# Graph network layers: edge attention, propagation, graph attention, tensor-product messages

A Trainium2 kernel in raw Bass, and a series of changes to it. Each change is traced through the code, then its result is given.

The kernel runs twelve stages in turn on 3125 nodes in 25 tiles of 128 and 53125 edges padded to 104 groups of 512. `node_tables` takes node tiles through a transpose and matmuls, two buffers deep, and stores the resulting rows to DRAM tables. `softmax_edges` gathers those rows per edge, keeps a running segment maximum by scans, sums messages with selection matmuls, and in the attention stage also adds edge weights into the matrix `d.A`, which `propagate` then applies ten times. `tensor_edges` sums tensor-product messages, and `finish_layer` ends each layer with a residual sum and normalisation. Each engine runs its own instruction stream, and within a stage only explicit semaphore counts order one engine, or one DMA, after another.

## The inputs

The reference program's inputs, by name, type and shape:

~~~text
x: float32 [3125, 128]
src: int32 [53125]
dst: int32 [53125]
edge_attr_9: float32 [53125, 9]
edge_weight: float32 [53125]
L0_gnn_W_in: float32 [128, 128]
L0_gnn_b_in: float32 [128]
L0_gnn_Wq: float32 [128, 128]
L0_gnn_bq: float32 [128]
L0_gnn_Wk: float32 [128, 128]
L0_gnn_bk: float32 [128]
L0_gnn_Wv: float32 [128, 128]
L0_gnn_bv: float32 [128]
L2_gnn_W: float32 [128, 128]
L2_gnn_att_src: float32 [4, 32]
L2_gnn_att_dst: float32 [4, 32]
L2_gnn_bias: float32 [128]
L2_gnn_gamma: float32 [128]
L2_gnn_beta: float32 [128]
L3_gnn_w0: float32 [32, 1, 32]
L3_gnn_w1: float32 [32, 1, 32]
L3_gnn_w2: float32 [32, 1, 32]
L3_gnn_w3: float32 [32, 1, 32]
L3_gnn_w4: float32 [32, 1, 32]
~~~

## The kernel

This version passes the check below. Parts that the changes do not touch are left out, as marked.

~~~python
import numpy as np
import concourse.bass as bass
from concourse import mybir
from contextlib import ExitStack
F32 = mybir.dt.float32
I32 = mybir.dt.int32
ALU = mybir.AluOpType
ACT = mybir.ActivationFunctionType
AX = mybir.AxisListType.X
P = 128
N = 3125
E = 53125
D = 128
G = 4
GE = G * P
NG = 2 * -(-E // (2 * GE))
EP = NG * GE
TN = -(-N // P)
NC = TN * P
TW = TN + 1
NP = TW * P
PAD_DST = NC - 1
MASK = 1.0e30
TRASH = NC * NC
EPS = 1.0e-5
STEPS = 10
ALPHA = 0.1
class Stage:
    def __init__(self, nc, name):
        self.nc, self.name, self.stack = nc, name, ExitStack()
    def __enter__(self):
        return self
    def __exit__(self, *error):
        return self.stack.__exit__(*error)
    def sb(self, name, shape, dtype=F32):
        return self.stack.enter_context(self.nc.sbuf_tensor(f"{self.name}_{name}", shape, dtype))
    def ps(self, name, shape):
        size = int(np.prod(shape[1:]))
        bank = self.stack.enter_context(self.nc.psum_tensor(f"{self.name}_{name}", [P, -(-size // 512) * 512], F32))
        dims = " ".join(f"d{k}" for k in range(1, len(shape)))
        sizes = {f"d{k}": shape[k] for k in range(2, len(shape))}
        return bank[0:shape[0], 0:size].rearrange(f"p ({dims}) -> p {dims}", **sizes)
    def sem(self, name):
        return self.stack.enter_context(self.nc.semaphore(f"{self.name}_{name}"))
    def block(self):
        return self.stack.enter_context(self.nc.Block())
def bc(ap, axis, n):
    shape = list(ap.shape)
    return ap.unsqueeze(axis).to_broadcast(shape[:axis] + [n] + shape[axis:])
def prepare(nc, d, c):
    with Stage(nc, "prep") as s:
# ... lines 52 to 65 left out
        def _(sp):
            sp.dma_start(cur[:], d.dst[1:EP + 1].rearrange("(p c) -> p c", p=P)).then_inc(loaded, 16)
            sp.dma_start(prv[:], d.dst[0:EP].rearrange("(p c) -> p c", p=P)).then_inc(loaded, 16)
            sp.dma_start(src[:], d.src.rearrange("(p c) -> p c", p=P)).then_inc(loaded, 16)
            sp.dma_start(c.bases[:], d.bases).then_inc(loaded, 16)
            sp.dma_start(c.x[:], d.x.rearrange("(t p) f -> p t f", p=P)).then_inc(loaded, 16)
            sp.wait_ge(zeroed, 2)
            for t in range(TN):
                rows = d.A[t * P * NC:(t + 1) * P * NC].rearrange("(p r) -> p r", p=P)
                sp.dma_start(rows, zeros[:]).then_inc(stored, 16)
            sp.dma_start(d.A[TRASH:TRASH + P].rearrange("(p r) -> p r", p=P), zeros[:, 0:1]).then_inc(stored, 16)
            sp.dma_start(d.brk[EP:EP + 1].rearrange("(p r) -> p r", p=1), end[:]).then_inc(stored, 16)
            sp.wait_ge(brk_ready, 1)
            sp.dma_start(d.brk[0:EP].rearrange("(p c) -> p c", p=P), brk[:]).then_inc(stored, 16)
            sp.wait_ge(key_ready, 1)
            sp.dma_start(d.key.rearrange("(p c) -> p c", p=P), key[:]).then_inc(stored, 16)
            sp.wait_ge(loaded, 80)
            sp.wait_ge(stored, 16 * (TN + 4))
        @block.gpsimd
        def _(pool):
            nc.gpsimd.memset(c.ident[:], 1.0).then_inc(ones, 1)
            nc.gpsimd.memset(c.lower[:], 1.0).then_inc(ones, 1)
            nc.gpsimd.iota(iota_i[:], pattern=[[1, P]], base=0, channel_multiplier=0).then_inc(iotas, 1)
            nc.gpsimd.iota(pid_i[:], pattern=[[0, 1]], base=0, channel_multiplier=1).then_inc(iotas, 1)
            pool.wait_ge(ones, 2)
            nc.gpsimd.affine_select(out=c.ident[:], in_=c.ident[:], compare_op=ALU.is_equal, fill=0.0,
                                    base=0, pattern=[[-1, P]], channel_multiplier=1).then_inc(made, 1)
            nc.gpsimd.affine_select(out=c.lower[:], in_=c.lower[:], compare_op=ALU.is_gt, fill=0.0,
                                    base=0, pattern=[[-1, P]], channel_multiplier=1).then_inc(made, 1)
            pool.wait_ge(made, 2)
        @block.vector
        def _(dve):
            nc.vector.memset(zeros[:], 0.0).then_inc(zeroed, 1)
            nc.vector.memset(end[:], -MASK).then_inc(zeroed, 1)
            dve.wait_ge(iotas, 2)
            nc.vector.tensor_copy(c.iota[:], iota_i[:]).then_inc(moved, 1)
            nc.vector.tensor_copy(c.pid[:], pid_i[:]).then_inc(moved, 1)
            dve.wait_ge(loaded, 80)
            nc.vector.tensor_tensor(brk[:], prv[:], cur[:], ALU.subtract).then_inc(moved, 1)
            dve.wait_ge(moved, 3)
            nc.vector.tensor_scalar(c.trash[:], c.pid[:], float(TRASH), None, ALU.add).then_inc(moved, 1)
            nc.vector.tensor_scalar(brk[:], brk[:], MASK, None, ALU.mult).then_inc(brk_ready, 1)
            nc.vector.scalar_tensor_tensor(key[:], cur[:], float(NC), src[:], ALU.mult,
                                           ALU.add).then_inc(key_ready, 1)
            dve.wait_ge(moved, 4)
def node_tables(nc, c, s, loads, fix, w_row, stores, hidden=None, b_row=None):
# ... lines 112 to 125 left out
    def _(sp):
        sp.wait_ge(cleared, 1)
        for tile, source in loads:
            sp.dma_start(tile, source).then_inc(loaded, 16)
        with sp.Fori(0, TW // 2) as i:
            for b in range(2):
                sp.wait_ge(rows_ready, i * 2 + (b + 1))
                for table, a, z in stores:
                    sp.dma_start(table[bass.ds((i * 2 + b) * P, P), :], rows[b][:, a:z]).then_inc(stored[b], 16)
        for b in range(2):
            sp.wait_ge(stored[b], 16 * len(stores) * (TW // 2 + 1))
    @block.vector
    def _(dve):
        count = [0]
        def chain(instruction):
            count[0] += 1
            instruction.then_inc(chained, 1)
            dve.wait_ge(chained, count[0])
        fix.clear(chain)
        dve.sem_inc(cleared, 1)
        dve.wait_ge(loaded, 16 * len(loads))
        fix.finish(chain)
        dve.sem_inc(weights, 1)
        for b in range(2):
            dve.sem_inc(stored[b], 16 * len(stores))
        with dve.Fori(0, TW // 2) as i:
            for b in range(2):
                t = i * 2 + b
                dve.wait_ge(transposed, t)
                nc.vector.tensor_copy(xs[b][:], c.x[:, bass.ds(t, 1), :]).then_inc(staged, 1)
                dve.wait_ge(multiplied, t + 1)
                dve.wait_ge(stored[b], (i + 1) * (16 * len(stores)))
                if b_row is None:
                    nc.vector.tensor_copy(rows[b][:], p_rows[b][:]).then_inc(rows_ready, 1)
                else:
                    nc.vector.tensor_tensor(rows[b][:], p_rows[b][:], b_row[:], ALU.add).then_inc(rows_ready, 1)
    @block.scalar
    def _(act):
        act.wait_ge(weights, 1)
        with act.Fori(0, TW // 2) as i:
            for b in range(2):
                act.wait_ge(transposed, i * 2 + (b + 1))
                nc.scalar.copy(xt[b][:], p_xt[b][:]).then_inc(xt_ready, 1)
                if hidden:
                    act.wait_ge(hid, i * 2 + (b + 1))
                    nc.scalar.activation(ht[b][:], p_ht[b][:], ACT.Identity, bias=hidden[1][:]).then_inc(ht_ready, 1)
    @block.tensor
    def _(pe):
        pe.wait_ge(weights, 1)
        with pe.Fori(0, TW // 2) as i:
            for b in range(2):
                t = i * 2 + b
                pe.wait_ge(staged, t + 1)
                nc.tensor.transpose(p_xt[b][:], xs[b][:], c.ident[:]).then_inc(transposed, 1)
                pe.wait_ge(xt_ready, t + 1)
                if hidden:
                    nc.tensor.matmul(p_ht[b][:], hidden[0][:], xt[b][:], start=True, stop=True).then_inc(hid, 1)
                    pe.wait_ge(ht_ready, t + 1)
                nc.tensor.matmul(p_rows[b][:], (ht if hidden else xt)[b][:], w_row[:], start=True,
                                 stop=True).then_inc(multiplied, 1)
class Fix:
    def __init__(self, clear, finish):
        self.clear, self.finish = clear, finish
def attention_tables(nc, d, c):
    with Stage(nc, "qkv") as s:
        w_in = s.sb("w_in", [P, D])
        b_in = s.sb("b_in", [P, 1])
        w_qkv = s.sb("w_qkv", [P, 3 * D])
        b_qkv = s.sb("b_qkv", [P, 3 * D])
# ... lines 195 to 197 left out
        def finish(chain):
            chain(nc.vector.tensor_scalar(w_qkv[:, 0:D], w_qkv[:, 0:D], 0.25, None, ALU.mult))
            chain(nc.vector.tensor_scalar(b_qkv[:, 0:D], b_qkv[:, 0:D], 0.25, None, ALU.mult))
        node_tables(nc, c, s, loads, Fix(lambda chain: None, finish), w_qkv,
                    [(d.q_rows, 0, D), (d.kv_rows, D, 3 * D)], (w_in, b_in), b_qkv)
def gat_tables(nc, d, c):
    H, HD = 4, 32
# ... lines 205 to 213 left out
        def clear(chain):
            chain(nc.vector.memset(b0[:], 0.0))
            chain(nc.vector.tensor_copy(heads[:, 0:D], c.ident[:]))
            chain(nc.vector.memset(heads[:, D:], 0.0))
        node_tables(nc, c, s, loads, Fix(clear, lambda chain: None), heads,
                    [(d.xw_rows, 0, D + H), (d.dst_rows, D + H, D + 2 * H)], (w, b0))
U = 32
TPW = D + 7 * U
# ... lines 222 to 233 left out
        def clear(chain):
            chain(nc.vector.memset(w[:], 0.0))
            chain(nc.vector.memset(v2[:], 0.0))
# ... lines 237 to 244 left out
def softmax_edges(nc, d, c, name, H, window, table, V0, acc, scatter):
    dots = H == 8
    WD, TD, HD = window.shape[1], table.shape[1], D // H
    with Stage(nc, name) as s:
# ... lines 249 to 274 left out
        p_sum = s.ps("p_sum", [P, G, 2, P])
        if scatter:
            key_row = [s.sb(f"key_row{b}", [P, GE]) for b in two]
            wcol = [s.sb(f"wcol{b}", [P, G]) for b in two]
            key = s.sb("key", [P, G])
            same = s.sb("same", [P, G, P])
            repeats = s.sb("repeats", [P, G])
            first = s.sb("first", [P, G])
            to_f = s.sb("to_f", [P, G])
            to = [s.sb(f"to{b}", [P, G], I32) for b in two]
            add = [s.sb(f"add{b}", [P, G]) for b in two]
            p_add = s.ps("p_add", [P, G])
            same_ready, added, targets, added_up = (
                s.sem(n) for n in ("same_ready", "added", "targets", "added_up"))
        ready = [s.sem(f"ready{b}") for b in two]
        gathered = [s.sem(f"gathered{b}") for b in two]
        (offsets, messages, done, picked, expanded, scored, flipped, topped, lowered, exped, weighed, summed, vec, spread_ready,
         awayed) = (s.sem(n) for n in ("offsets", "messages", "done", "picked", "expanded", "scored", "flipped", "topped", "lowered",
                                       "exped", "weighed", "summed", "vec", "spread_ready", "awayed"))
        LOADS = (3 + G + (2 if scatter else 0)) * 16
        VEC = 3 + G + (1 if dots else 5) + (G + 4 if scatter else 0)
        pattern = "p t (d h) -> p t d h" if dots else "p t (h d) -> p t h d"
        block = s.block()
        @block.sync
        def _(sp):
            with sp.Fori(0, NG // 2) as i:
                for b in two:
                    g = i * 2 + b
                    sp.wait_ge(done, g + 1)
                    sp.dma_start(cols[b][:], d.cols[bass.ds(g, 1), :, :]).then_inc(ready[b], 16)
                    sp.dma_start(dst_row[b][:], bc(d.dst[bass.ds(g * GE + 1, GE)], 0, P)).then_inc(ready[b], 16)
                    sp.dma_start(brk_row[b][:], bc(d.brk[bass.ds(g * GE, GE + 1)], 0, H)).then_inc(ready[b], 16)
                    if scatter:
                        sp.dma_start(key_row[b][:], bc(d.key[bass.ds(g * GE, GE)], 0, P)).then_inc(ready[b], 16)
                        sp.dma_start(wcol[b][:], d.wcol[bass.ds(g, 1), :, :]).then_inc(ready[b], 16)
                    for t in range(G):
                        base = sp.value_load(c.bases[0:1, bass.ds(g * G + t, 1)], min_val=0, max_val=NC - 1)
                        sp.dma_start(win[b][:, t, :], window[bass.ds(base, P), :]).then_inc(ready[b], 16)
        @block.gpsimd
        def _(pool):
            with pool.Fori(0, NG // 2) as i:
                for b in two:
                    g = i * 2 + b
                    pool.wait_ge(ready[b], (i + 1) * LOADS)
                    for t in range(G):
                        pool.indirect_dma_start(
                            gat[b][:, t, :], None, table,
                            bass.IndirectOffsetOnAxis(ap=cols[b][:, t:t + 1], axis=0)).then_inc(gathered[b], 16)
                    if scatter:
                        pool.wait_ge(targets, (g + 1) * 2)
                        for t in range(G):
                            pool.wait_ge(added_up, (g * G + t) * 16)
                            pool.indirect_dma_start(
                                d.A.rearrange("(n o) -> n o", o=1),
                                bass.IndirectOffsetOnAxis(ap=to[b][:, t:t + 1], axis=0),
                                add[b][:, t:t + 1], None, compute_op=ALU.add).then_inc(added_up, 16)
            if scatter:
                pool.wait_ge(added_up, NG * G * 16)
        @block.scalar
        def _(act):
            with act.Fori(0, NG // 2) as i:
                for b in two:
                    g = i * 2 + b
                    act.wait_ge(offsets, (g + 1) * 2)
                    act.wait_ge(ready[b], (i + 1) * LOADS)
                    for t in range(G):
                        nc.scalar.activation(away[:, 0, t * P:(t + 1) * P], dst_row[b][:, t * P:(t + 1) * P], ACT.Abs,
                                             bias=off[b][:, 1, t:t + 1]).then_inc(awayed, 1)
                        nc.scalar.activation(away[:, 1, t * P:(t + 1) * P], c.iota[:], ACT.Abs,
                                             bias=off[b][:, 0, t:t + 1]).then_inc(awayed, 1)
                    act.wait_ge(awayed, (g + 1) * 2 * G)
                    nc.scalar.activation(pick_t[b][:], away[:, 0, :].rearrange("p (t e) -> p t e", t=G), ACT.Relu,
                                         scale=-1.0, bias=1.0).then_inc(picked, 1)
                    if dots:
                        nc.scalar.activation(pick[b][:], away[:, 1, :].rearrange("p (t e) -> p t e", t=G), ACT.Relu,
                                             scale=-1.0, bias=1.0).then_inc(picked, 1)
                    else:
                        for t in range(G):
                            last = nc.scalar.activation(pick[b][:, t, :], away[:, 1, t * P:(t + 1) * P], ACT.Relu,
                                                        scale=count[b][:, 1, t:t + 1], bias=count[b][:, 0, t:t + 1])
                        last.then_inc(picked, 1)
                    act.wait_ge(picked, (g + 1) * 2)
                    act.wait_ge(topped, g + 1)
                    nc.scalar.activation(decay[:], step_up[:], ACT.Exp, scale=-1.0).then_inc(exped, 1)
                    act.wait_ge(lowered, g + 1)
                    nc.scalar.activation(
                        prob[:].rearrange(pattern, h=H), bc(less[:], 2, HD) if dots else bc(less[:], 3, HD),
                        ACT.Exp).then_inc(exped, 1)
        @block.vector
        def _(dve):
# ... lines 365 to 368 left out
            else:
                view, like = spread[:].rearrange("h (k d) -> h k d", k=H), bc(heads, 2, HD)
            nc.vector.tensor_copy(view, like).then_inc(spread_ready, 1)
            nc.vector.memset(top[1][:], -MASK).then_inc(spread_ready, 1)
            nc.vector.memset(acc[:], 0.0).then_inc(spread_ready, 1)
            dve.wait_ge(spread_ready, 3)
            with dve.Fori(0, NG // 2) as i:
                for b in two:
                    g = i * 2 + b
                    n = [0]
                    def step(instruction, wait=True):
                        n[0] += 1
                        instruction.then_inc(vec, 1)
                        if wait:
                            dve.wait_ge(vec, g * VEC + n[0])
                    src, dst, base, after = (cols[b][:, k * G:(k + 1) * G] for k in range(4))
                    dve.wait_ge(ready[b], (i + 1) * LOADS)
                    if not dots:
                        step(nc.vector.tensor_tensor(count[b][:, 1, :], after, dst, ALU.not_equal))
                        step(nc.vector.tensor_scalar(count[b][:, 0, :], count[b][:, 1, :], 1.0, None, ALU.add))
                        step(nc.vector.tensor_scalar(count[b][:, 1, :], count[b][:, 0, :], -1.0, None, ALU.mult))
                    nc.vector.tensor_tensor(off[b][:, 0, :], base, dst, ALU.subtract).then_inc(offsets, 1)
                    nc.vector.tensor_scalar(off[b][:, 1, :], base, c.pid[:], -1.0, ALU.add,
                                            ALU.mult).then_inc(offsets, 1)
                    dve.wait_ge(gathered[b], (i + 1) * G * 16)
                    if scatter:
# ... lines 395 to 405 left out
                        dve.wait_ge(added, g + 1)
                        nc.vector.tensor_tensor(add[b][:], p_add[:], wcol[b][:], ALU.add).then_inc(targets, 1)
                    dve.wait_ge(expanded, g + 1)
                    if dots:
                        step(nc.vector.tensor_tensor(prod[:], p_exp[:], gat[b][:, :, 0:D], ALU.mult))
                        nc.vector.tensor_reduce(score[b][:], prod[:].rearrange("p t (d h) -> p t h d", h=H), AX,
                                                ALU.add).then_inc(scored, 1)
                    else:
                        step(nc.vector.tensor_tensor(prod[:, :, 0:H], p_exp[:], gat[b][:, :, D:D + H], ALU.add))
                        step(nc.vector.tensor_scalar(prod[:, :, H:2 * H], prod[:, :, 0:H], 0.2, None, ALU.mult))
                        nc.vector.tensor_tensor(score[b][:], prod[:, :, 0:H], prod[:, :, H:2 * H],
                                                ALU.max).then_inc(scored, 1)
                    dve.wait_ge(flipped, g + 1)
                    step(nc.vector.tensor_tensor_scan(run[:], brk_row[b][:, 0:GE], p_score[:],
                                                      top[1 - b][:, GE - 1:GE], ALU.add, ALU.max))
                    step(nc.vector.tensor_tensor_scan(top[b][:, ::-1], brk_row[b][:, GE:0:-1], run[:, ::-1],
                                                      -MASK, ALU.add, ALU.max))
                    nc.vector.tensor_scalar(step_up[:], top[b][:, 0:1], top[1 - b][:, GE - 1:GE], 0.0,
                                            ALU.subtract, ALU.max).then_inc(topped, 1)
                    dve.wait_ge(weighed, 2 * g + 1)
                    nc.vector.tensor_tensor(less[:], score[b][:],
                                            p_top[:],
                                            ALU.subtract).then_inc(lowered, 1)
                    dve.wait_ge(exped, 2 * g + 2)
                    nc.vector.tensor_tensor(msg[:], gat[b][:, :, V0:V0 + D], prob[:], ALU.mult).then_inc(messages, 1)
                    dve.wait_ge(weighed, 2 * g + 2)
                    step(nc.vector.tensor_copy(decay_f[:], p_decay[:]))
                    dve.wait_ge(summed, g + 1)
                    for t in range(G):
                        base = dve.value_load(c.bases[0:1, bass.ds(g * G + t, 1)], min_val=0, max_val=NC - 1)
# ... lines 436 to 442 left out
                        else:
                            instruction.then_inc(done, 1)
                            dve.wait_ge(done, g + 3)
                    assert n[0] == VEC
        @block.tensor
        def _(pe):
            pe.wait_ge(spread_ready, 3)
            with pe.Fori(0, NG // 2) as i:
                for b in two:
                    g = i * 2 + b
                    pe.wait_ge(ready[b], (i + 1) * LOADS)
                    pe.wait_ge(picked, g * 2 + 1)
                    for t in range(G):
                        last = nc.tensor.matmul(p_exp[:, t, :], pick_t[b][:, t, :], win[b][:, t, :],
                                                start=True, stop=True)
                    last.then_inc(expanded, 1)
                    if scatter:
                        pe.wait_ge(same_ready, g + 1)
                        for t in range(G):
                            last = nc.tensor.matmul(p_add[:, t:t + 1], same[:, t, :], wcol[b][:, t:t + 1],
                                                    start=True, stop=True)
                        last.then_inc(added, 1)
                    pe.wait_ge(scored, g + 1)
                    for t in range(G):
                        last = nc.tensor.transpose(p_score[:, t * P:(t + 1) * P], score[b][:, t, :], c.ident[:])
                    last.then_inc(flipped, 1)
                    pe.wait_ge(topped, g + 1)
                    for t in range(G):
                        last = nc.tensor.transpose(p_top[:, t, :], top[b][:, t * P:(t + 1) * P],
                                                   c.ident[0:H, 0:H])
                    last.then_inc(weighed, 1)
                    pe.wait_ge(exped, 2 * g + 1)
                    nc.tensor.matmul(p_decay[:], spread[:], decay[:], start=True,
                                     stop=True).then_inc(weighed, 1)
                    pe.wait_ge(picked, g * 2 + 2)
                    pe.wait_ge(messages, g + 1)
                    for t in range(G):
                        nc.tensor.matmul(p_sum[:, t, 0, :], msg[:, t, :], pick[b][:, t, :], start=True, stop=True)
                        last = nc.tensor.matmul(p_sum[:, t, 1, :], prob[:, t, :], pick[b][:, t, :],
                                                start=True, stop=True)
                    last.then_inc(summed, 1)
def finish_layer(nc, d, c, name, divide=None, inner=None, out=None):
    with Stage(nc, name) as s:
        y = s.sb("y", [P, TN, D])
        sq = s.sb("sq", [P, TN, D])
# ... lines 488 to 497 left out
        def _(sp):
            if inner:
                for k in range(3):
                    sp.dma_start(rows[:, k, :], bc(inner[k], 0, P)).then_inc(loaded, 16)
            if out is not None:
                sp.wait_ge(ended, 1)
                whole = N // P
                sp.dma_start(out[0:whole * P, :].rearrange("(t p) f -> p t f", p=P),
                             c.x[:, 0:whole, :]).then_inc(stored, 16)
                sp.dma_start(out[whole * P:N, :], c.x[0:N - whole * P, whole, :]).then_inc(stored, 16)
                sp.wait_ge(stored, 32)
        @block.tensor
        def _(pe):
            pe.wait_ge(quotient, 1)
            for q, (a, z) in enumerate(quads):
                for t in range(a, z):
                    last = nc.tensor.transpose(p_t[q][:, t - a, :], c.acc[:, 0, t * P:(t + 1) * P], c.ident[:])
                last.then_inc(flipped, 1)
        @block.scalar
        def _(act):
            var = stats[:, 1, :]
            for k in range(2 if inner else 1):
                act.wait_ge(asked, k + 1)
                nc.scalar.activation(stats[:, 2, :], var, ACT.Sqrt).then_inc(rooted, 1)
        @block.vector
        def _(dve):
            count = [0]
            def chain(instruction):
                count[0] += 1
                instruction.then_inc(chained, 1)
                dve.wait_ge(chained, count[0])
            norms = [0]
            def layernorm():
                mean, var, std = (stats[:, k, :] for k in range(3))
                chain(nc.vector.tensor_reduce(mean, y[:], AX, ALU.add))
                chain(nc.vector.tensor_scalar(mean, mean, 1.0 / D, None, ALU.mult))
                chain(nc.vector.tensor_tensor(y[:], y[:], bc(mean, 2, D), ALU.subtract))
                chain(nc.vector.tensor_tensor(sq[:], y[:], y[:], ALU.mult))
                chain(nc.vector.tensor_reduce(var, sq[:], AX, ALU.add))
                nc.vector.tensor_scalar(var, var, 1.0 / D, EPS, ALU.mult, ALU.add).then_inc(asked, 1)
                norms[0] += 1
                dve.wait_ge(rooted, norms[0])
                chain(nc.vector.reciprocal(std, std))
                chain(nc.vector.tensor_tensor(y[:], y[:], bc(std, 2, D), ALU.mult))
            if divide is not None:
                chain(nc.vector.tensor_scalar(den, den, divide, 1.0e-30, ALU.add, ALU.max))
                chain(nc.vector.reciprocal(den, den))
                chain(nc.vector.tensor_tensor(yt, yt, den, ALU.mult))
            dve.sem_inc(quotient, 1)
            if inner:
                dve.wait_ge(loaded, 48)
            bias, gamma, beta = (bc(rows[:, k, :], 1, TN) for k in range(3))
            for q, (a, z) in enumerate(quads):
                dve.wait_ge(flipped, q + 1)
                other = bias[:, a:z, :] if inner else x[:, a:z, :]
                chain(nc.vector.tensor_tensor(y[:, a:z, :], p_t[q][:, 0:z - a, :], other, ALU.add))
            if inner:
                layernorm()
                chain(nc.vector.tensor_tensor(y[:], y[:], gamma, ALU.mult))
                chain(nc.vector.tensor_tensor(y[:], y[:], beta, ALU.add))
                chain(nc.vector.tensor_tensor(y[:], y[:], x, ALU.add))
            layernorm()
            chain(nc.vector.tensor_copy(x, y[:]))
            dve.sem_inc(ended, 1)
def propagate(nc, d, c):
    RING, KEEP = 4, 5
    CH = 512
    chunks = [(k, min(k + CH, NC)) for k in range(0, NC, CH)]
    assert (TN - KEEP) % RING == 0
    with Stage(nc, "prop") as s:
# ... lines 568 to 582 left out
        A = d.A[0:NC * NC].rearrange("(k p r) -> k p r", k=TN, p=P)
        @block.sync
        def _(sp):
            for k in range(KEEP):
                sp.dma_start(kept[:, k, :], A[k]).then_inc(kept_in, 16)
            for k in range(RING):
                sp.sem_inc(used[k], 1)
            with sp.Fori(0, STEPS) as i:
                for k in range(KEEP, TN):
                    slot, turn = (k - KEEP) % RING, (k - KEEP) // RING
                    sp.wait_ge(used[slot], i * turns + (turn + 1))
                    sp.dma_start(ring[slot][:], A[k]).then_inc(landed[slot], 16)
        @block.tensor
        def _(pe):
            for q, (a, z) in enumerate(quads):
                if q:
                    pe.wait_ge(x01_ready, q)
                for t in range(a, z):
                    last = nc.tensor.transpose(p_t[:, t - a, :], c.x[:, t, :], c.ident[:])
                last.then_inc(x_flipped, 1)
            pe.wait_ge(h_ready, len(quads))
            pe.wait_ge(x01_ready, len(quads))
            pe.wait_ge(kept_in, 16 * KEEP)
            with pe.Fori(0, STEPS) as i:
                for k in range(TN):
                    if k >= KEEP:
                        slot, turn = (k - KEEP) % RING, (k - KEEP) // RING
                        pe.wait_ge(landed[slot], (i * turns + (turn + 1)) * 16)
                    rows = kept[:, k, :] if k < KEEP else ring[slot][:]
                    for n, (a, z) in enumerate(chunks):
                        last = nc.tensor.matmul(p_h[:, a:z], h[:, k, :], rows[:, a:z], start=k == 0,
                                                stop=k == TN - 1)
                        if k == TN - 1:
                            last.then_inc(block_done, 1)
                    if KEEP <= k < TN - 1:
                        last.then_inc(used[slot], 1)
                    elif k == TN - 1:
                        pe.wait_ge(block_done, (i + 1) * len(chunks))
                        pe.sem_inc(used[slot], 1)
                for q, (a, z) in enumerate(quads):
                    pe.wait_ge(evacuated, i * len(chunks) + (z * P + CH - 1) // CH)
                    pe.wait_ge(h_ready, i * len(quads) + len(quads) + q)
                    for t in range(a, z):
                        last = nc.tensor.transpose(p_t[:, t - a, :], ht[:, t * P:(t + 1) * P], c.ident[:])
                    last.then_inc(flipped, 1)
                pe.wait_ge(h_ready, i * len(quads) + 2 * len(quads))
        @block.vector
        def _(dve):
            for q, (a, z) in enumerate(quads):
                dve.wait_ge(x_flipped, q + 1)
                nc.vector.tensor_scalar(x01[:, a * P:z * P], p_t[:, 0:z - a, :].rearrange("p t n -> p (t n)"),
                                        ALPHA, None, ALU.mult).then_inc(x01_ready, 1)
            with dve.Fori(0, STEPS) as i:
                for n, (a, z) in enumerate(chunks):
                    dve.wait_ge(block_done, i * len(chunks) + (n + 1))
                    nc.vector.scalar_tensor_tensor(ht[:, a:z], p_h[:, a:z], 1.0 - ALPHA, x01[:, a:z], ALU.mult,
                                                   ALU.add).then_inc(evacuated, 1)
        @block.scalar
        def _(act):
            for a, z in quads:
                nc.scalar.copy(h[:, a:z, :], c.x[:, a:z, :]).then_inc(h_ready, 1)
            with act.Fori(0, STEPS) as i:
                for q, (a, z) in enumerate(quads):
                    act.wait_ge(flipped, i * len(quads) + (q + 1))
                    nc.scalar.copy(h[:, a:z, :], p_t[:, 0:z - a, :]).then_inc(h_ready, 1)
def tensor_edges(nc, d, c):
    a, b6, c6 = 10 ** -0.5, 30 ** -0.5, 2 * 30 ** -0.5
    with Stage(nc, "tp") as s:
        two = range(2)
        NT = NG * G
        attr = s.sb("attr", [P, NT, 9])
        mat = s.sb("mat", [P, NT, 3, 3])
        cols = [s.sb(f"cols{b}", [P, 4 * G], I32) for b in two]
        gat = [s.sb(f"gat{b}", [P, G, TPW]) for b in two]
        off = [s.sb(f"off{b}", [P, G]) for b in two]
        away = s.sb("away", [P, GE])
        pick = [s.sb(f"pick{b}", [P, G, P]) for b in two]
        msg = [s.sb(f"msg{b}", [P, G, 5, P]) for b in two]
        p_sum = [s.ps(f"p_sum{b}", [P, G, P]) for b in two]
        attr_in, chained, cleared, offsets, awayed, picked, messages, summed, done = (
            s.sem(n) for n in ("attr_in", "chained", "cleared", "offsets", "awayed", "picked", "messages", "summed",
                               "done"))
        ready = [s.sem(f"ready{b}") for b in two]
        gathered = [s.sem(f"gathered{b}") for b in two]
        block = s.block()
        @block.sync
        def _(sp):
            sp.dma_start(attr[:], d.attr).then_inc(attr_in, 16)
            with sp.Fori(0, NG // 2) as i:
                for b in two:
                    g = i * 2 + b
                    sp.wait_ge(done, (g + 1) * G)
                    sp.dma_start(cols[b][:], d.cols[bass.ds(g, 1), :, :]).then_inc(ready[b], 16)
        @block.gpsimd
        def _(pool):
            with pool.Fori(0, NG // 2) as i:
                for b in two:
                    pool.wait_ge(ready[b], (i + 1) * 16)
                    for t in range(G):
                        pool.indirect_dma_start(
                            gat[b][:, t, :], None, d.tp_rows,
                            bass.IndirectOffsetOnAxis(ap=cols[b][:, t:t + 1], axis=0)).then_inc(gathered[b], 16)
        @block.scalar
        def _(act):
            with act.Fori(0, NG // 2) as i:
                for b in two:
                    g = i * 2 + b
                    act.wait_ge(offsets, g + 1)
                    for t in range(G):
                        nc.scalar.activation(away[:, t * P:(t + 1) * P], c.iota[:], ACT.Abs,
                                             bias=off[b][:, t:t + 1]).then_inc(awayed, 1)
                    act.wait_ge(awayed, (g + 1) * G)
                    nc.scalar.activation(pick[b][:], away[:].rearrange("p (t e) -> p t e", t=G), ACT.Relu,
                                         scale=-1.0, bias=1.0).then_inc(picked, 1)
                    act.wait_ge(picked, g + 1)
        @block.vector
        def _(dve):
            count = [0]
            def chain(instruction):
                count[0] += 1
                instruction.then_inc(chained, 1)
                dve.wait_ge(chained, count[0])
            dve.sem_inc(done, 2 * G)
            chain(nc.vector.memset(c.acc[:, 0, :], 0.0))
            for b in two:
                chain(nc.vector.memset(msg[b][:, :, 4, 0:U], 0.0))
            dve.wait_ge(attr_in, 16)
            y2 = [attr[:, :, 4 + j] for j in range(5)]
            for i, k, j, f in ((0, 1, 1, a), (1, 0, 1, a), (0, 2, 0, a), (2, 0, 0, a), (1, 2, 3, a), (2, 1, 3, a),
                               (1, 1, 2, c6), (0, 0, 2, -b6), (2, 2, 2, -b6)):
                chain(nc.vector.tensor_scalar(mat[:, :, i, k], y2[j], f, None, ALU.mult))
            for i, f in ((0, -a), (2, a)):
                chain(nc.vector.scalar_tensor_tensor(mat[:, :, i, i], y2[4], f, mat[:, :, i, i], ALU.mult, ALU.add))
            with dve.Fori(0, NG // 2) as i:
                for b in two:
                    g = i * 2 + b
                    dve.wait_ge(ready[b], (i + 1) * 16)
                    nc.vector.tensor_tensor(off[b][:], cols[b][:, 2 * G:3 * G], cols[b][:, G:2 * G],
                                            ALU.subtract).then_inc(offsets, 1)
                    dve.wait_ge(gathered[b], (i + 1) * G * 16)
                    y = attr[:, bass.ds(g * G, G), :]
                    m = mat[:, bass.ds(g * G, G), :, :]
                    row, o = gat[b], msg[b]
                    nc.vector.tensor_tensor(o[:, :, 0, :], row[:, :, 0:D], bc(y[:, :, 0], 2, D),
                                            ALU.mult).then_inc(messages, 1)
                    nc.vector.tensor_tensor(o[:, :, 1, U:].rearrange("p t (w k) -> p t w k", k=3),
                                            bc(row[:, :, D:D + U], 3, 3), bc(y[:, :, 1:4], 2, U),
                                            ALU.mult).then_inc(messages, 1)
                    nc.vector.tensor_tensor(o[:, :, 1:4, 0:U],
                                            row[:, :, D + U:D + 4 * U].rearrange("p t (j w) -> p t j w", j=3),
                                            bc(y[:, :, 1:4], 3, U), ALU.mult).then_inc(messages, 1)
                    for j in range(3):
                        v = row[:, :, D + (4 + j) * U:D + (5 + j) * U]
                        nc.vector.tensor_tensor(o[:, :, 2 + j, U:].rearrange("p t (w k) -> p t w k", k=3),
                                                bc(v, 3, 3), bc(m[:, :, j, :], 2, U),
                                                ALU.mult).then_inc(messages, 1)
                for b in two:
                    g = i * 2 + b
                    dve.wait_ge(summed, g + 1)
                    for t in range(G):
                        base = dve.value_load(c.bases[0:1, bass.ds(g * G + t, 1)], min_val=0, max_val=NC - 1)
                        at = c.acc[:, 0, bass.ds(base, P)]
                        nc.vector.tensor_tensor(at, at, p_sum[b][:, t, :], ALU.add).then_inc(done, 1)
                        dve.wait_ge(done, g * G + (2 * G + t + 1))
        @block.tensor
        def _(pe):
            with pe.Fori(0, NG // 2) as i:
                for b in two:
                    g = i * 2 + b
                    pe.wait_ge(picked, g + 1)
                    pe.wait_ge(messages, (g + 1) * 6)
                    for t in range(G):
                        for k in range(5):
                            last = nc.tensor.matmul(p_sum[b][:, t, :], msg[b][:, t, k, :], pick[b][:, t, :],
                                                    start=k == 0, stop=k == 4)
                    last.then_inc(summed, 1)
class Names:
    pass
_IN = ["x", "src", "dst", "bases", "cols", "wcol", "attr", "W_in", "b_in", "Wq", "bq", "Wk", "bk", "Wv", "bv", "W2",
       "att_src", "att_dst", "bias", "gamma", "beta", "w0", "w1", "w2", "w3", "w4"]
def build(nc, args, out, upto=99):
    d, c = Names(), Names()
    for name, ap in args.items():
        d.__dict__[name] = ap
    d.w = [args[f"w{k}"] for k in range(5)]
    def scratch(name, shape):
        return nc.dram_tensor(f"scratch_{name}", shape, F32, kind="Internal").ap()
    d.A = scratch("A", (NC * NC + P,))
    d.brk = scratch("brk", (EP + 1,))
    d.key = scratch("key", (EP,))
    d.q_rows = scratch("q_rows", (NP, D))
    d.kv_rows = scratch("kv_rows", (NP, 2 * D))
    d.xw_rows = scratch("xw_rows", (NP, D + 4))
    d.dst_rows = scratch("dst_rows", (NP, 4))
    d.tp_rows = scratch("tp_rows", (NP, TPW))
    with Stage(nc, "all") as s:
        c.x = s.sb("x", [P, TW, D])
        c.acc = s.sb("acc", [P, 2, NP])
        c.bases = s.sb("bases", [1, NG * G], I32)
        c.ident = s.sb("ident", [P, P])
        c.lower = s.sb("lower", [P, P])
        c.iota = s.sb("iota", [P, P])
        c.pid = s.sb("pid", [P, 1])
        c.trash = s.sb("trash", [P, 1])
        steps = [lambda: prepare(nc, d, c),
                 lambda: attention_tables(nc, d, c),
                 lambda: softmax_edges(nc, d, c, "attn", 8, d.q_rows, d.kv_rows, D, c.acc, True),
                 lambda: finish_layer(nc, d, c, "fin0", divide=0.0, out=out if upto == 4 else None),
                 lambda: propagate(nc, d, c),
                 lambda: finish_layer(nc, d, c, "fin1", out=out if upto == 6 else None),
                 lambda: gat_tables(nc, d, c),
                 lambda: softmax_edges(nc, d, c, "gat", 4, d.dst_rows, d.xw_rows, 0, c.acc, False),
                 lambda: finish_layer(nc, d, c, "fin2", divide=1e-16, inner=(d.bias, d.gamma, d.beta),
                                      out=out if upto == 9 else None),
                 lambda: tensor_tables(nc, d, c),
                 lambda: tensor_edges(nc, d, c),
                 lambda: finish_layer(nc, d, c, "fin3", out=out)]
        for step in steps[:upto]:
            step()
# ... lines 802 to 809 left out
    def by_group(v):
        return v.reshape(NG, G, P).transpose(0, 2, 1)
# ... lines 812 to 825 left out
def kernel(**inputs):
# ... lines 827 to 830 left out
    args = {k: nc.dram_tensor(f"in_{k}", v.shape, mybir.dt.from_np(v.dtype), kind="ExternalInput").ap()
            for k, v in arrays.items()}
    out = nc.dram_tensor("out", (N, D), F32, kind="ExternalOutput").ap()
# ... lines 834 to 837 left out
~~~

## The check

Each version is built for the chip and then run in the instruction-level simulator with its race detector on. The run must end, and the outputs must be finite and agree with the reference within bounds. A version can fail by a data race (a PSUM bank conflict among them), a semaphore race, a deadlock, NaN or inf, wrong values, a read of memory that it has not written, or a refusal by the build. The simulator fills memory that was never written with NaN and refuses most reads of bytes that still belong to an earlier tile.

## Change 1, to the kernel above

~~~diff
--- before.py
+++ after.py
@@ -151,7 +151,7 @@
         with dve.Fori(0, TW // 2) as i:
             for b in range(2):
                 t = i * 2 + b
-                dve.wait_ge(transposed, t)
+                dve.wait_ge(transposed, t + 1)
                 nc.vector.tensor_copy(xs[b][:], c.x[:, bass.ds(t, 1), :]).then_inc(staged, 1)
                 dve.wait_ge(multiplied, t + 1)
                 dve.wait_ge(stored[b], (i + 1) * (16 * len(stores)))
@@ -164,7 +164,7 @@
         act.wait_ge(weights, 1)
         with act.Fori(0, TW // 2) as i:
             for b in range(2):
-                act.wait_ge(transposed, i * 2 + (b + 1))
+                act.wait_ge(transposed, i * 2 + (b + 2))
                 nc.scalar.copy(xt[b][:], p_xt[b][:]).then_inc(xt_ready, 1)
                 if hidden:
                     act.wait_ge(hid, i * 2 + (b + 1))
@@ -172,6 +172,7 @@
     @block.tensor
     def _(pe):
         pe.wait_ge(weights, 1)
+        pe.sem_inc(transposed, 1)
         with pe.Fori(0, TW // 2) as i:
             for b in range(2):
                 t = i * 2 + b
@@ -288,8 +289,8 @@
                 s.sem(n) for n in ("same_ready", "added", "targets", "added_up"))
         ready = [s.sem(f"ready{b}") for b in two]
         gathered = [s.sem(f"gathered{b}") for b in two]
-        (offsets, messages, done, picked, expanded, scored, flipped, topped, lowered, exped, weighed, summed, vec, spread_ready,
-         awayed) = (s.sem(n) for n in ("offsets", "messages", "done", "picked", "expanded", "scored", "flipped", "topped", "lowered",
+        (passed, offsets, messages, done, picked, expanded, scored, flipped, topped, lowered, exped, weighed, summed, vec, spread_ready,
+         awayed) = (s.sem(n) for n in ("passed", "offsets", "messages", "done", "picked", "expanded", "scored", "flipped", "topped", "lowered",
                                        "exped", "weighed", "summed", "vec", "spread_ready", "awayed"))
         LOADS = (3 + G + (2 if scatter else 0)) * 16
         VEC = 3 + G + (1 if dots else 5) + (G + 4 if scatter else 0)
@@ -316,14 +317,15 @@
                 for b in two:
                     g = i * 2 + b
                     pool.wait_ge(ready[b], (i + 1) * LOADS)
+                    pool.sem_inc(passed, 1)
                     for t in range(G):
                         pool.indirect_dma_start(
                             gat[b][:, t, :], None, table,
                             bass.IndirectOffsetOnAxis(ap=cols[b][:, t:t + 1], axis=0)).then_inc(gathered[b], 16)
                     if scatter:
                         pool.wait_ge(targets, (g + 1) * 2)
+                        pool.sem_inc(passed, 1)
                         for t in range(G):
-                            pool.wait_ge(added_up, (g * G + t) * 16)
                             pool.indirect_dma_start(
                                 d.A.rearrange("(n o) -> n o", o=1),
                                 bass.IndirectOffsetOnAxis(ap=to[b][:, t:t + 1], axis=0),
@@ -468,8 +470,8 @@
                     last.then_inc(flipped, 1)
                     pe.wait_ge(topped, g + 1)
                     for t in range(G):
-                        last = nc.tensor.transpose(p_top[:, t, :], top[b][:, t * P:(t + 1) * P],
-                                                   c.ident[0:H, 0:H])
+                        last = nc.tensor.matmul(p_top[:, t, :], top[b][:, t * P:(t + 1) * P], c.ident[0:H, 0:H],
+                                                start=True, stop=True)
                     last.then_inc(weighed, 1)
                     pe.wait_ge(exped, 2 * g + 1)
                     nc.tensor.matmul(p_decay[:], spread[:], decay[:], start=True,
@@ -659,8 +661,8 @@
         pick = [s.sb(f"pick{b}", [P, G, P]) for b in two]
         msg = [s.sb(f"msg{b}", [P, G, 5, P]) for b in two]
         p_sum = [s.ps(f"p_sum{b}", [P, G, P]) for b in two]
-        attr_in, chained, cleared, offsets, awayed, picked, messages, summed, done = (
-            s.sem(n) for n in ("attr_in", "chained", "cleared", "offsets", "awayed", "picked", "messages", "summed",
+        attr_in, passed, chained, offsets, awayed, picked, messages, summed, done = (
+            s.sem(n) for n in ("attr_in", "passed", "chained", "offsets", "awayed", "picked", "messages", "summed",
                                "done"))
         ready = [s.sem(f"ready{b}") for b in two]
         gathered = [s.sem(f"gathered{b}") for b in two]
@@ -678,6 +680,7 @@
             with pool.Fori(0, NG // 2) as i:
                 for b in two:
                     pool.wait_ge(ready[b], (i + 1) * 16)
+                    pool.sem_inc(passed, 1)
                     for t in range(G):
                         pool.indirect_dma_start(
                             gat[b][:, t, :], None, d.tp_rows,
@@ -756,15 +759,34 @@
                             last = nc.tensor.matmul(p_sum[b][:, t, :], msg[b][:, t, k, :], pick[b][:, t, :],
                                                     start=k == 0, stop=k == 4)
                     last.then_inc(summed, 1)
-class Names:
+class Dram:
+    def __init__(self, args):
+        self.x = args["x"]
+        self.src = args["src"]
+        self.dst = args["dst"]
+        self.bases = args["bases"]
+        self.cols = args["cols"]
+        self.wcol = args["wcol"]
+        self.attr = args["attr"]
+        self.W_in = args["W_in"]
+        self.b_in = args["b_in"]
+        self.Wq = args["Wq"]
+        self.bq = args["bq"]
+        self.Wk = args["Wk"]
+        self.bk = args["bk"]
+        self.Wv = args["Wv"]
+        self.bv = args["bv"]
+        self.W2 = args["W2"]
+        self.att_src = args["att_src"]
+        self.att_dst = args["att_dst"]
+        self.bias = args["bias"]
+        self.gamma = args["gamma"]
+        self.beta = args["beta"]
+        self.w = [args[f"w{k}"] for k in range(5)]
+class Chip:
     pass
-_IN = ["x", "src", "dst", "bases", "cols", "wcol", "attr", "W_in", "b_in", "Wq", "bq", "Wk", "bk", "Wv", "bv", "W2",
-       "att_src", "att_dst", "bias", "gamma", "beta", "w0", "w1", "w2", "w3", "w4"]
-def build(nc, args, out, upto=99):
-    d, c = Names(), Names()
-    for name, ap in args.items():
-        d.__dict__[name] = ap
-    d.w = [args[f"w{k}"] for k in range(5)]
+def build(nc, args, out, upto=12):
+    d, c = Dram(args), Chip()
     def scratch(name, shape):
         return nc.dram_tensor(f"scratch_{name}", shape, F32, kind="Internal").ap()
     d.A = scratch("A", (NC * NC + P,))
~~~

The change starts `transposed` one higher and raises the vector and scalar waits on it, drops the per-transfer `added_up` wait, adds `passed` increments, makes the `p_top` transposes matmuls, and replaces `Names` with `Dram` and `Chip`. Two things are to be checked: whether each accumulating transfer into `d.A` is complete before the next one touches the same elements, and whether each wait on `transposed` covers the transpose it guards.

`key` is `cur` times `NC` plus `src`, the position of an edge in `d.A`. The matmul into `p_add[:, t:t + 1]` combines `same[:, t, :]` with `wcol[b][:, t:t + 1]`, so it sums over one tile of 128 edges only, and an edge repeated in two tiles names one element twice. Pool waits on `targets` once per group and then issues four transfers with `compute_op=ALU.add`. Transfer 1 of group g brings `added_up` to (4g + 2) * 16, and transfer 2 is issued with no wait for that value; Pool's remaining wait on it, 104 * 4 * 16 = 6656, stands after the loop. The Trainium skill's DMA page says that an accumulate reads its destination and writes it later, and that only a waited semaphore orders two DMAs. Transfer 2 therefore reads `d.A` unordered against transfer 1's write, which is a data race.

At `transposed` the count starts at 1. The vector wait t + 1 covers transposes 0 to t - 1, and the scalar wait t + 2 covers transpose t, so both guards hold. The additions of one group into `d.A` remain unordered.

Verdict: it fails with a data race.

Result: the version failed with a data race.

~~~text
RaceCondition: Single-core race (core 0)
READ(scratch_A) without proper synchronization with prior op WRITE(scratch_A) that updates attn_added_up to 800, but this READ only waited on attn_added_up >= 768. Both are SDMA packets (numbered per (queue, engine) ring, over the whole run, in the order their producers registered them): prior is packet #101 on SWDGE queue 0 (qPoolDynamic) engine 13; current is packet #102 on SWDGE queue 0 (qPoolDynamic) engine 0: different SDMA engines of one queue, and nothing but a waited semaphore orders packets across engines. Remedy: wait the earlier DMA's semaphore before issuing the later one, or keep  [cut]
[cut]
~~~

## Change 2, to the kernel above

~~~diff
--- before.py
+++ after.py
@@ -164,7 +164,7 @@
         act.wait_ge(weights, 1)
         with act.Fori(0, TW // 2) as i:
             for b in range(2):
-                act.wait_ge(transposed, i * 2 + (b + 1))
+                act.wait_ge(transposed, i * 2 + (b + 2))
                 nc.scalar.copy(xt[b][:], p_xt[b][:]).then_inc(xt_ready, 1)
                 if hidden:
                     act.wait_ge(hid, i * 2 + (b + 1))
@@ -172,6 +172,7 @@
     @block.tensor
     def _(pe):
         pe.wait_ge(weights, 1)
+        pe.sem_inc(transposed, 1)
         with pe.Fori(0, TW // 2) as i:
             for b in range(2):
                 t = i * 2 + b
@@ -288,8 +289,8 @@
                 s.sem(n) for n in ("same_ready", "added", "targets", "added_up"))
         ready = [s.sem(f"ready{b}") for b in two]
         gathered = [s.sem(f"gathered{b}") for b in two]
-        (offsets, messages, done, picked, expanded, scored, flipped, topped, lowered, exped, weighed, summed, vec, spread_ready,
-         awayed) = (s.sem(n) for n in ("offsets", "messages", "done", "picked", "expanded", "scored", "flipped", "topped", "lowered",
+        (passed, offsets, messages, done, picked, expanded, scored, flipped, topped, lowered, exped, weighed, summed, vec, spread_ready,
+         awayed) = (s.sem(n) for n in ("passed", "offsets", "messages", "done", "picked", "expanded", "scored", "flipped", "topped", "lowered",
                                        "exped", "weighed", "summed", "vec", "spread_ready", "awayed"))
         LOADS = (3 + G + (2 if scatter else 0)) * 16
         VEC = 3 + G + (1 if dots else 5) + (G + 4 if scatter else 0)
@@ -316,20 +317,21 @@
                 for b in two:
                     g = i * 2 + b
                     pool.wait_ge(ready[b], (i + 1) * LOADS)
+                    pool.sem_inc(passed, 1)
                     for t in range(G):
                         pool.indirect_dma_start(
                             gat[b][:, t, :], None, table,
                             bass.IndirectOffsetOnAxis(ap=cols[b][:, t:t + 1], axis=0)).then_inc(gathered[b], 16)
                     if scatter:
                         pool.wait_ge(targets, (g + 1) * 2)
+                        pool.sem_inc(passed, 1)
                         for t in range(G):
-                            pool.wait_ge(added_up, (g * G + t) * 16)
                             pool.indirect_dma_start(
                                 d.A.rearrange("(n o) -> n o", o=1),
                                 bass.IndirectOffsetOnAxis(ap=to[b][:, t:t + 1], axis=0),
                                 add[b][:, t:t + 1], None, compute_op=ALU.add).then_inc(added_up, 16)
-            if scatter:
-                pool.wait_ge(added_up, NG * G * 16)
+                            pool.wait_ge(added_up, (g * G + (t + 1)) * 16)
+                            pool.sem_inc(passed, 1)
         @block.scalar
         def _(act):
             with act.Fori(0, NG // 2) as i:
@@ -468,8 +470,8 @@
                     last.then_inc(flipped, 1)
                     pe.wait_ge(topped, g + 1)
                     for t in range(G):
-                        last = nc.tensor.transpose(p_top[:, t, :], top[b][:, t * P:(t + 1) * P],
-                                                   c.ident[0:H, 0:H])
+                        last = nc.tensor.matmul(p_top[:, t, :], top[b][:, t * P:(t + 1) * P], c.ident[0:H, 0:H],
+                                                start=True, stop=True)
                     last.then_inc(weighed, 1)
                     pe.wait_ge(exped, 2 * g + 1)
                     nc.tensor.matmul(p_decay[:], spread[:], decay[:], start=True,
@@ -659,8 +661,8 @@
         pick = [s.sb(f"pick{b}", [P, G, P]) for b in two]
         msg = [s.sb(f"msg{b}", [P, G, 5, P]) for b in two]
         p_sum = [s.ps(f"p_sum{b}", [P, G, P]) for b in two]
-        attr_in, chained, cleared, offsets, awayed, picked, messages, summed, done = (
-            s.sem(n) for n in ("attr_in", "chained", "cleared", "offsets", "awayed", "picked", "messages", "summed",
+        attr_in, passed, chained, offsets, awayed, picked, messages, summed, done = (
+            s.sem(n) for n in ("attr_in", "passed", "chained", "offsets", "awayed", "picked", "messages", "summed",
                                "done"))
         ready = [s.sem(f"ready{b}") for b in two]
         gathered = [s.sem(f"gathered{b}") for b in two]
@@ -678,6 +680,7 @@
             with pool.Fori(0, NG // 2) as i:
                 for b in two:
                     pool.wait_ge(ready[b], (i + 1) * 16)
+                    pool.sem_inc(passed, 1)
                     for t in range(G):
                         pool.indirect_dma_start(
                             gat[b][:, t, :], None, d.tp_rows,
~~~

The change starts `transposed` one higher and raises only the scalar wait on it, moves each `added_up` wait behind its transfer, adds `passed` increments, and makes the `p_top` transposes matmuls. Two things are to be checked: whether `xs[b]` is rewritten only after the transpose that reads it under the unchanged vector wait, and whether accumulating transfers into `d.A` never overlap, across groups as well.

`xs[b]` is written by the vector copy of turn t and was last read by the transpose of turn t - 2. PE adds 1 to `transposed` before its loop, so the unchanged `dve.wait_ge(transposed, t)` is met once transposes 0 to t - 2 are complete. The vector engine has also left turn t - 1 through `multiplied` at t, a matmul that PE issues only after `xt_ready` at t. The scalar wait, t + 2, needs t + 1 transposes, including its own. Both sides of `xs[b]` and `p_xt[b]` are covered.

Transfer n = g * G + t adds 16 to `added_up`, and Pool then waits for (n + 1) * 16, everything issued so far. The Trainium skill's DMA page says that the full 16 means the data has landed. Transfer 3 of a group is awaited at (g + 1) * 64 before the next group starts, and the final wait is 416 * 16 = 6656. No two accumulates overlap.

The `p_top` matmuls multiply `top[b]` by an identity corner, each into its own columns.

Verdict: it passes the check.

Result: the version passed the check.

## Change 3, on top of change 2

~~~diff
--- before.py
+++ after.py
@@ -164,7 +164,7 @@
         act.wait_ge(weights, 1)
         with act.Fori(0, TW // 2) as i:
             for b in range(2):
-                act.wait_ge(transposed, i * 2 + (b + 2))
+                act.wait_ge(transposed, i * 2 + (b + 1))
                 nc.scalar.copy(xt[b][:], p_xt[b][:]).then_inc(xt_ready, 1)
                 if hidden:
                     act.wait_ge(hid, i * 2 + (b + 1))
@@ -172,7 +172,6 @@
     @block.tensor
     def _(pe):
         pe.wait_ge(weights, 1)
-        pe.sem_inc(transposed, 1)
         with pe.Fori(0, TW // 2) as i:
             for b in range(2):
                 t = i * 2 + b
@@ -317,21 +316,21 @@
                 for b in two:
                     g = i * 2 + b
                     pool.wait_ge(ready[b], (i + 1) * LOADS)
-                    pool.sem_inc(passed, 1)
                     for t in range(G):
                         pool.indirect_dma_start(
                             gat[b][:, t, :], None, table,
                             bass.IndirectOffsetOnAxis(ap=cols[b][:, t:t + 1], axis=0)).then_inc(gathered[b], 16)
                     if scatter:
                         pool.wait_ge(targets, (g + 1) * 2)
-                        pool.sem_inc(passed, 1)
                         for t in range(G):
+                            pool.wait_ge(added_up, (g * G + t) * 16)
+                            pool.sem_inc(passed, 1)
                             pool.indirect_dma_start(
                                 d.A.rearrange("(n o) -> n o", o=1),
                                 bass.IndirectOffsetOnAxis(ap=to[b][:, t:t + 1], axis=0),
                                 add[b][:, t:t + 1], None, compute_op=ALU.add).then_inc(added_up, 16)
-                            pool.wait_ge(added_up, (g * G + (t + 1)) * 16)
-                            pool.sem_inc(passed, 1)
+            if scatter:
+                pool.wait_ge(added_up, NG * G * 16)
         @block.scalar
         def _(act):
             with act.Fori(0, NG // 2) as i:
~~~

The change takes back the early increment of `transposed`, puts each `added_up` wait ahead of its transfer with a final wait after the loop, and removes the `passed` increments after the `ready[b]` and `targets` waits in `softmax_edges`. Two things are to be checked: whether the gathers into `gat[b]` stay ordered behind the loads of `cols[b]`, and whether each accumulating transfer into `d.A` follows the previous one's completion.

Per group SP issues `cols`, `dst_row`, `brk_row` and four `win` loads on `ready[b]`, plus `key_row` and `wcol` when scattering. That is 9 * 16 = 144 with scatter and 7 * 16 = 112 without, exactly `LOADS`. Pool still stops at `pool.wait_ge(ready[b], (i + 1) * LOADS)` ahead of the first gather, and this total is reached only when every load of that turn has landed. The removed `passed` increments stood behind the waits and guarded nothing, so the gathers read a complete `cols[b]`.

Transfer n = g * G + t adds 16 to `added_up`. Ahead of it Pool waits for n * 16, the sum of all n transfers before it, in this group and in earlier ones. The last, n = 415, waits for 6640, and the wait after the loop asks for 6656. Each accumulate starts after its predecessor has completed.

With `transposed` starting at 0, the vector wait t covers transposes 0 to t - 1 and the scalar wait t + 1 covers transpose t, so `xs[b]` and `p_xt[b]` stay guarded.

Verdict: it passes the check.

Result: the version passed the check.

## Change 4, on top of change 2

~~~diff
--- before.py
+++ after.py
@@ -151,7 +151,7 @@
         with dve.Fori(0, TW // 2) as i:
             for b in range(2):
                 t = i * 2 + b
-                dve.wait_ge(transposed, t)
+                dve.wait_ge(transposed, t + 1)
                 nc.vector.tensor_copy(xs[b][:], c.x[:, bass.ds(t, 1), :]).then_inc(staged, 1)
                 dve.wait_ge(multiplied, t + 1)
                 dve.wait_ge(stored[b], (i + 1) * (16 * len(stores)))
@@ -759,15 +759,34 @@
                             last = nc.tensor.matmul(p_sum[b][:, t, :], msg[b][:, t, k, :], pick[b][:, t, :],
                                                     start=k == 0, stop=k == 4)
                     last.then_inc(summed, 1)
-class Names:
+class Dram:
+    def __init__(self, args):
+        self.x = args["x"]
+        self.src = args["src"]
+        self.dst = args["dst"]
+        self.bases = args["bases"]
+        self.cols = args["cols"]
+        self.wcol = args["wcol"]
+        self.attr = args["attr"]
+        self.W_in = args["W_in"]
+        self.b_in = args["b_in"]
+        self.Wq = args["Wq"]
+        self.bq = args["bq"]
+        self.Wk = args["Wk"]
+        self.bk = args["bk"]
+        self.Wv = args["Wv"]
+        self.bv = args["bv"]
+        self.W2 = args["W2"]
+        self.att_src = args["att_src"]
+        self.att_dst = args["att_dst"]
+        self.bias = args["bias"]
+        self.gamma = args["gamma"]
+        self.beta = args["beta"]
+        self.w = [args[f"w{k}"] for k in range(5)]
+class Chip:
     pass
-_IN = ["x", "src", "dst", "bases", "cols", "wcol", "attr", "W_in", "b_in", "Wq", "bq", "Wk", "bk", "Wv", "bv", "W2",
-       "att_src", "att_dst", "bias", "gamma", "beta", "w0", "w1", "w2", "w3", "w4"]
-def build(nc, args, out, upto=99):
-    d, c = Names(), Names()
-    for name, ap in args.items():
-        d.__dict__[name] = ap
-    d.w = [args[f"w{k}"] for k in range(5)]
+def build(nc, args, out, upto=12):
+    d, c = Dram(args), Chip()
     def scratch(name, shape):
         return nc.dram_tensor(f"scratch_{name}", shape, F32, kind="Internal").ap()
     d.A = scratch("A", (NC * NC + P,))
~~~

The change raises the vector wait on `transposed` by one in `node_tables`, replaces `Names` with `Dram` and `Chip`, and sets the default of `upto` to 12. Two things are to be checked: whether every `d` attribute that the stages read is set by `Dram` or `build`, and whether the vector wait on `transposed` can be met each turn while protecting `xs[b]`.

`Dram` copies 21 inputs by name: `x`, `src`, `dst`, `bases`, `cols`, `wcol`, `attr`, the weights and biases up to `W2`, then `att_src`, `att_dst`, `bias`, `gamma` and `beta`. These are the entries of `_IN` before `w0`, and the five `w` arrays go into the list `self.w`, as `d.w` held them before. `build` adds `A`, `brk`, `key` and the five row tables to `d`, and fills `c`, a plain `Chip`, with its eight tensors. The step list has twelve entries, so `steps[:12]` is the whole list. Apart from `_IN` and the single attributes `w0` to `w4`, which no printed line outside the removed ones reads, the names stay available and all stages run.

PE passes `weights`, which the vector engine increments before its own loop, and then adds 1 to `transposed`. Turn 0's vector wait for 1 is thus met before any copy is needed. At turn t the wait for t + 1 asks for transposes 0 to t - 1; the last of them needs `staged` at t, which the copy of turn t - 1 supplied. `xs[b]`, last read by transpose t - 2, is free, and no wait depends on a later copy.

Verdict: it passes the check.

Result: the version passed the check.

## Change 5, on top of change 4

~~~diff
--- before.py
+++ after.py
@@ -164,7 +164,7 @@
         act.wait_ge(weights, 1)
         with act.Fori(0, TW // 2) as i:
             for b in range(2):
-                act.wait_ge(transposed, i * 2 + (b + 2))
+                act.wait_ge(transposed, i * 2 + (b + 1))
                 nc.scalar.copy(xt[b][:], p_xt[b][:]).then_inc(xt_ready, 1)
                 if hidden:
                     act.wait_ge(hid, i * 2 + (b + 1))
~~~

The change lowers the scalar engine's wait on `transposed` in `node_tables` by one, leaving the tensor engine's increment before its loop and the vector wait as they are. Two things are to be checked: whether the vector wait on `transposed` keeps `xs[b]` intact until its transpose has read it, and whether the copy into `xt[b]` starts only after that turn's transpose has written `p_xt[b]`.

`transposed` is 1 before PE's loop and t + 2 once transpose t is complete. The vector wait `dve.wait_ge(transposed, t + 1)` therefore needs transposes 0 to t - 1, while `xs[b]` was last read by transpose t - 2. `xs[b]` stays intact.

The scalar wait is now `i * 2 + (b + 1)`, that is t + 1, which needs only transposes 0 to t - 1. In turn 0 it asks for 1, and `pe.sem_inc(transposed, 1)` alone supplies it. The attention tables come first: ACT passes `weights`, sees the 1 and starts `nc.scalar.copy(xt[b][:], p_xt[b][:])` on `p_xt[0]`. PE meanwhile needs `staged` at 1 from the vector copy before it issues the transpose into `p_xt[0]`. PE's wait on `xt_ready` comes after that transpose, so nothing orders PE's write with ACT's read in either direction.

The Trainium skill's PSUM page says that two engines on one bank and quadrant at once raise a collision error. The copy can also take contents that this turn's transpose has not written, and the following matmul would use them.

Verdict: it fails with a data race.

Result: the version failed with a data race.

~~~text
PsumBankConflict: PSUM bank conflict (core 0): PE WRITE(qkv_p_xt0) and the earlier Activation READ(qkv_p_xt0) both use PSUM bank 0, partitions 0-31, and nothing orders them: the earlier instruction is Activation instruction #1 and engine PE is only synchronized with Activation instructions through #0. Two engines may not access one 2048-byte PSUM bank within the same 32-partition quadrant at the same time, reads included and whether or not their bytes overlap (here partitions 0-127 on Activation and 0-127 on PE): the bank is one single-ported RAM per partition and the hardware does not arbitrate. On trn2 the NEFF runs to completion and NRT reports TRAINIUM_NC_ERROR_TYPE_PSUM_COLLISION (NRT_EXEC_COMPLETED_WITH_ERR, code 1004), a colliding read can return corrupted data and a colliding Activation or DVE write is mostly dropped; measured for every pairing of a PE write, an Activation read or write and a DVE read or write in one block, clean across quadrants and across banks. Order the two with a semaphore wait, or put them on different banks. (neuron-cc's scheduler fences such pairs, in a pass concourse does not run; Tile serializes the accesses to each PSUM bank.)
[cut]
~~~

## Change 6, on top of change 4

~~~diff
--- before.py
+++ after.py
@@ -172,7 +172,6 @@
     @block.tensor
     def _(pe):
         pe.wait_ge(weights, 1)
-        pe.sem_inc(transposed, 1)
         with pe.Fori(0, TW // 2) as i:
             for b in range(2):
                 t = i * 2 + b
~~~

The change removes the tensor engine's increment of `transposed` before its loop in `node_tables`, leaving the vector and scalar waits on that semaphore unchanged. Two things are to be checked: whether the vector engine's wait on `transposed` before its first copy into `xs[b]` can be met, and whether the scalar engine's wait before its copy into `xt[b]` is reachable in every turn.

Without the increment before the loop, `transposed` starts at 0 and rises only through the transpose `nc.tensor.transpose(p_xt[b][:], xs[b][:], c.ident[:])`, one per turn. In turn 0 the vector engine first executes `dve.wait_ge(transposed, t + 1)`, a wait for 1. Its copy into `xs[0]`, which would bring `staged` to 1, stands behind that wait. PE in turn 0 executes `pe.wait_ge(staged, t + 1)`, also a wait for 1, ahead of its first transpose. The vector engine needs PE's transpose, and PE needs the vector engine's copy; both counts are 0, and the circle is closed in the first call, the attention tables. SP then waits forever for `rows_ready` at 1.

The scalar wait `i * 2 + (b + 2)` asks for 2 in turn 0. If PE did issue its one transpose, it would then wait for `xt_ready` at 1, which ACT's copy behind that wait would supply, so this is a second circle. The vector circle is met first, because it stops PE before any transpose. The run cannot end.

Verdict: it deadlocks.

Result: the version deadlocked.

~~~text
DeadlockException: Deadlock detected!
simulate(): machine quiescent with 16 timeline(s) still parked — deadlock:
  Core 0: PE waits for DVE, DVE waits for PE.
  The program has branches, so an instruction said to be still to come may never run.
  Core 0: PE is stuck at I-271 (Matmult, kernel.py:179): qkv_staged (Sem113) is 0 and must be >= 1. DVE I-203 (TensorCopy, kernel.py:155) would add 1, but comes 1 instruction after I-3697, where DVE is stuck; 1 more instruction would add to it.
  Core 0: DVE is stuck at I-3697 (FusedRegOps, just before kernel.py:155): qkv_transposed (Sem114) is 0 and must be >= 1. PE I-271 (Matmult, kernel.py:179) would add 1, but PE is stuck at it; 1 more instruction would add to it.
[cut]
~~~
